# A change to a kernel

A Trainium2 kernel in raw Bass. Each change is traced through the code before it is run; then its result is given, and at the end why.

## The inputs

From the reference program:

~~~python
kernel_name = 'mk_prb_d1_jaxref_r8_8176f8'
_drawn_inputs = setup_inputs
def setup_inputs(seed: int=0):
    np.random.seed(seed)
    _w = jnp.asarray
    def _L0_attn_setup():
        import jax, jax.numpy as jnp
        import numpy as np
        B, S, D, H, DH = (4, 256, 128, 16, 64)
        SCALE = 1.0 / DH ** 0.5
        LN_EPS = 1e-05
        def _layer_norm(x, gamma, beta):
            mu = jnp.mean(x, axis=-1, keepdims=True)
            var = jnp.mean(jnp.square(x - mu), axis=-1, keepdims=True)
            return gamma * (x - mu) * jax.lax.rsqrt(var + LN_EPS) + beta
        key = jax.random.key(seed)
        ks = jax.random.split(key, 5)
        h = jax.random.normal(ks[0], (B, S, D), dtype=jnp.float32)
        Wq = SCALE * jax.random.normal(ks[1], (D, H * DH), dtype=jnp.float32)
        Wk = SCALE * jax.random.normal(ks[2], (D, H * DH), dtype=jnp.float32)
        Wv = SCALE * jax.random.normal(ks[3], (D, H * DH), dtype=jnp.float32)
        Wo = SCALE * jax.random.normal(ks[4], (H * DH, D), dtype=jnp.float32)
        gamma = jnp.ones((D,), dtype=jnp.float32)
        beta = jnp.zeros((D,), dtype=jnp.float32)
        return {'h': h, 'Wq': Wq, 'Wk': Wk, 'Wv': Wv, 'Wo': Wo, 'gamma': gamma, 'beta': beta}
    _L0_attn_in = _L0_attn_setup()
    def _L0_ffn_setup():
        import jax, jax.numpy as jnp
        import numpy as np
        D_MODEL, D_FF, N_EXPERTS, TOP_K = (128, 256, 8, 2)
        B, S = (2, 256)
        key = jax.random.key(seed)
        ks = jax.random.split(key, 6)
        sd = 1.0 / np.sqrt(D_MODEL)
        sf = 1.0 / np.sqrt(D_FF)
        return {'x': jax.random.normal(ks[0], (B, S, D_MODEL), jnp.float32), 'router_w': jax.random.normal(ks[1], (N_EXPERTS, D_MODEL), jnp.float32) * sd, 'gate_w': jax.random.normal(ks[2], (N_EXPERTS, D_MODEL, D_FF), jnp.float32) * sd, 'gate_b': jnp.zeros((N_EXPERTS, D_FF), jnp.float32), 'up_w': jax.random.normal(ks[3], (N_EXPERTS, D_MODEL, D_FF), jnp.float32) * sd, 'up_b': jnp.zeros((N_EXPERTS, D_FF), jnp.float32), 'down_w': jax.random.normal(ks[4], (N_EXPERTS, D_FF, D_MODEL), jnp.float32) * sf, 'down_b': jnp.zeros((N_EXPERTS, D_MODEL), jnp.float32)}
    _L0_ffn_in = _L0_ffn_setup()
    _d = {'L0_attn_h': _L0_attn_in['h'], 'L0_attn_Wq': _L0_attn_in['Wq'], 'L0_attn_Wk': _L0_attn_in['Wk'], 'L0_attn_Wv': _L0_attn_in['Wv'], 'L0_attn_Wo': _L0_attn_in['Wo'], 'L0_attn_gamma': _L0_attn_in['gamma'], 'L0_attn_beta': _L0_attn_in['beta'], 'L0_ffn_router_w': _L0_ffn_in['router_w'], 'L0_ffn_gate_w': _L0_ffn_in['gate_w'], 'L0_ffn_gate_b': _L0_ffn_in['gate_b'], 'L0_ffn_up_w': _L0_ffn_in['up_w'], 'L0_ffn_up_b': _L0_ffn_in['up_b'], 'L0_ffn_down_w': _L0_ffn_in['down_w'], 'L0_ffn_down_b': _L0_ffn_in['down_b']}
    _x0 = _d['L0_attn_h']
    _d['L0_attn_h'] = jax.random.normal(jax.random.fold_in(jax.random.key(seed), 1), (4, 512, 128), dtype=_x0.dtype)
    del _x0
    return _d
def setup_inputs(seed=0):
    import zlib
    import numpy as np
    out = dict(_drawn_inputs(seed))
    spreads = {'L0_attn_gamma': (1.0, 0.2),
     'L0_attn_beta': (0.0, 0.1),
     'L0_ffn_gate_b': (0.0, 0.339),
     'L0_ffn_up_b': (0.0, 0.336),
     'L0_ffn_down_b': (0.0, 0.1)}
    factors = {}
    for name, (base, spread) in spreads.items():
        noise = np.random.default_rng([zlib.crc32(name.encode()), seed]).standard_normal(out[name].shape)
        drawn = base * np.exp(spread * noise) if base else spread * noise
        out[name] = jnp.asarray(drawn.astype(out[name].dtype))
    for name, factor in factors.items():
        out[name] = (out[name] * factor).astype(out[name].dtype)
    return out
~~~

## The kernel

This version passes the check below. Parts that the changes do not touch are left out, as marked.

~~~python
from contextlib import ExitStack
import concourse.bass as bass
from concourse import mybir
ALU = mybir.AluOpType
ACT = mybir.ActivationFunctionType
AX = mybir.AxisListType
F32 = mybir.dt.float32
F32R = mybir.dt.float32r
P = 128
B, S, D = 4, 512, 128
T = B * S
NT = T // P
TB = S // P
DH = 64
NP = 8
E = 8
F = 256
NF = F // P
EPS = 1e-5
SCALE = DH ** -0.5
def layer_kernel(nc: bass.Bass, x, wq, wk, wv, wo, gamma, beta, router_w,
# ... lines 22 to 24 left out
    with ExitStack() as ctx:
        def sb(name, shape, dt=F32):
            return ctx.enter_context(nc.sbuf_tensor(name, shape, dt))
        def sem(name):
            return ctx.enter_context(nc.semaphore(name))
        ident = sb("ident", [P, P])
        ones = sb("ones", [P, P])
        ones_r = sb("ones_r", [P, P], F32R)
        pick = sb("pick", [P, TB])
        rest = sb("rest", [P, NT, D])
        xn = sb("xn", [P, NT, D])
        xt_hi = sb("xt_hi", [P, T], F32R)
        xt_lo = sb("xt_lo", [P, T], F32R)
        gb = sb("gb", [P, 2, D])
        prob = sb("prob", [P, NT, E])
        above = sb("above", [P, NT, E, E])[:, :, :, :]
        rank = sb("rank", [P, NT, E])[:, :, :]
        biast = sb("biast", [P, 2, E * NF])
        bias_now = sb("bias_now", [P, 2, 2, NF])
        down_bias = sb("down_bias", [E, D])
        small = sb("small", [P, 8, NT])
        stats = sb("stats", [P, NT, 6])
        mv = sb("mv", [P, NT, 2])
        stats2 = sb("stats2", [P, NT, 6])
        mv2 = sb("mv2", [P, NT, 2])
        rows = sb("rows", [P, 2, D])
        grow = sb("grow", [1, 2, D])
        rw_hi = sb("rw_hi", [P, E], F32R)
        rw_lo = sb("rw_lo", [P, E], F32R)
        wqk_hi = sb("wqk_hi", [P, 2, NP * P], F32R)
        wqk_lo = sb("wqk_lo", [P, 2, NP * P], F32R)
        wv_hi = sb("wv_hi", [P, NP * P], F32R)
        wv_lo = sb("wv_lo", [P, NP * P], F32R)
        wo_sb = sb("wo_sb", [P, NP, D])
        v_now = sb("v_now", [P, TB, NP * P])
# ... lines 60 to 64 left out
        q_top = sb("q_top", [P, 2, P])
# ... lines 66 to 75 left out
        wd = [sb(f"wd{i}", [P, NF, D])[:, :, :] for i in range(2)]
        hid = [sb(f"hid{i}", [P, NF, S])[:, :, :] for i in range(2)]
        gated = [sb(f"gated{c}", [P, S])[:, :] for c in range(NF)]
        probt = sb("probt", [E, S])[:, :]
        raw = probs[:, 1, :, :, :].rearrange("p k h s -> p (k h s)")
        wqk = raw[:, 0:2 * NP * P].rearrange("p (a n) -> p a n", a=2)
        wv_in = raw[:, 2 * NP * P:3 * NP * P]
        bias_rows, router_rows = rows[0:2 * E * NF, 0, :], rows[0:E, 1, :]
        psum = ctx.enter_context(nc.psum_tensor("psum", [P, 8, 512], F32))
        sc_bank, mx_bank = 0, 4
        v_bank = k_bank = 6
        q_bank = 7
        o_psum = psum[:, 6, :]
# ... lines 89 to 94 stand in the diff
        rows_loaded = sem("rows_loaded")
        wqk_loaded = sem("wqk_loaded")
        wo_loaded = sem("wo_loaded")
        const_made = sem("const_made")
        pick_made = sem("pick_made")
        wv_rounded = sem("wv_rounded")
        wv_split = sem("wv_split")
        wqk_rounded = sem("wqk_rounded")
        w_split = sem("w_split")
# ... lines 104 to 109 stand in the diff
        xt_hi_ready = sem("xt_hi_ready")
        xt_lo_ready = sem("xt_lo_ready")
        rows_turned = sem("rows_turned")
        rows_kept = sem("rows_kept")
        logits_ready = sem("logits_ready")
        logits_kept = sem("logits_kept")
        v_ready = sem("v_ready")
        v_kept = sem("v_kept")
# ... lines 118 to 128 left out
        top_scores = sem("top_scores")
        top_ready = sem("top_ready")
# ... lines 131 to 160 left out
        UNITS = NP * B
        LAST = UNITS - 1
        def slice_of(u):
            if u == 0:
                return None
            b, j = (u - 1) // NP, (u - 1) % NP
            if j < TB:
                return (TB * b + j, 1) if b else None
            return (TB * (b + 1) + j - TB, 0) if b + 1 < B else None
        def slices_before(u):
# ... lines 171 to 177 stand in the diff
        @block.tensor
        def _(pe):
            def turn(b, bank):
                for k in range(TB):
                    pe.wait_ge(xn_ready, TB * b + k + 1)
                    mm = pe.transpose(psum[:, bank, P * k:P * k + P], xn[:, TB * b + k, :], ident[:, :])
                mm.then_inc(xt_turned, 1)
# ... lines 185 to 194 stand in the diff
                cols, tok = slice(512 * half, 512 * half + 512), slice(P * t, P * t + P)
                o = psum[:, bank, :]
                pe.matmul(o, xt_hi[:, tok], wv_hi[:, cols], start=True, stop=False)
                pe.matmul(o, xt_hi[:, tok], wv_lo[:, cols], start=False, stop=False)
                pe.matmul(o, xt_lo[:, tok], wv_hi[:, cols], start=False, stop=True).then_inc(v_ready, 1)
            def route_logits(b, bank):
                pe.wait_ge(xt_lo_ready, b + 1)
                for t in range(TB * b, TB * b + TB):
                    at = E * (t % TB)
                    o, tok = psum[:, bank, at:at + E], slice(P * t, P * t + P)
                    pe.matmul(o, xt_hi[:, tok], rw_hi[:, :], start=True, stop=False)
                    pe.matmul(o, xt_hi[:, tok], rw_lo[:, :], start=False, stop=False)
                    mm = pe.matmul(o, xt_lo[:, tok], rw_hi[:, :], start=False, stop=True)
                mm.then_inc(logits_ready, 1)
            def project(u):
                b, pair = u // NP, u % NP
                tok, cols = slice(S * b, S * b + S), slice(P * pair, P * pair + P)
                if pair == 0:
                    pe.wait_ge(xt_lo_ready, b + 1)
# ... lines 214 to 217 left out
                for which, bank in ((1, k_bank), (0, q_bank)):
                    o = psum[:, bank, :]
# ... lines 220 to 226 left out
            def scores_for_max(u, qt):
# ... lines 228 to 232 left out
                for h in range(2):
                    of = slice(DH * h, DH * h + DH)
                    mm = pe.matmul(psum[:, mx_bank + h, :], q_hi[of, par, P * qt:P * qt + P], k_hi[of, par, :],
                                   start=True, stop=True)
                mm.then_inc(top_scores, 1)
            def turn_max(u):
                pe.wait_ge(top_ready, 4 * u + 4)
                pe.transpose(turned, q_top[:, u % 2, :], ident[:, :]).then_inc(top_turned, 1)
            def scores(u, kt):
                par, keys = u % 2, slice(P * kt, P * kt + P)
                for n, (of_k, of_q) in enumerate(((k_hi, q_hi), (k_lo, q_hi), (k_hi, q_lo))):
                    for h in range(2):
                        of = slice(DH * h, DH * h + DH)
                        pe.matmul(psum[:, sc_bank + 2 * (kt % 2) + h, :], of_k[of, par, keys], of_q[of, par, :],
                                  start=(n == 0), stop=False)
            def scores_shift(u, kt):
                for h in range(2):
                    of = slice(DH * h, DH * h + DH)
                    mm = pe.matmul(psum[:, sc_bank + 2 * (kt % 2) + h, :], ones_r[of, :], shift[of, u % 2, :],
                                   start=False, stop=True)
                mm.then_inc(scores_ready, 1)
            def values(u, kt):
                pair, par = u % NP, u % 2
                for h in range(2):
                    at = P * pair + DH * h
                    mm = pe.matmul(o_psum[DH * h:DH * h + DH, :], v_now[:, kt, at:at + DH],
                                   probs[:, par, kt, h, :], start=(kt == 0), stop=(kt == TB - 1))
                if kt == TB - 1:
                    mm.then_inc(pv_done, 1)
            def denominators(u):
# ... lines 263 to 265 left out
                for h in range(2):
                    mm = pe.matmul(den_psum[DH * h:DH * h + DH, :], ones[:, 0:DH], psums[:, u % 2, h, :],
                                   start=True, stop=True)
                mm.then_inc(den_ready, 1)
            def last_denominators():
                pe.wait_ge(part_sums, 2 * LAST + 1)
                pe.wait_ge(inv_ready, 2 * LAST)
                for h in range(2):
                    parts = (psums[:, LAST % 2, h, :], probs[:, LAST % 2, 2, h, :], probs[:, LAST % 2, 3, h, :])
                    for i, part in enumerate(parts):
                        mm = pe.matmul(den_psum[DH * h:DH * h + DH, :], ones[:, 0:DH], part,
                                       start=(i == 0), stop=(i == len(parts) - 1))
                mm.then_inc(den_ready, 1)
            def output_share(u):
                pe.wait_ge(o_ready, u + 1)
                bank = share_bank(u)
                for t in range(TB):
                    mm = pe.matmul(psum[:, bank, P * t:P * t + P], o_norm[:, P * t:P * t + P],
                                   wo_sb[:, u % NP, :], start=True, stop=True)
                mm.then_inc(wo_ready, 1)
            def unit(u):
                more = u + 1 < UNITS
                pe.wait_ge(lo_ready, 2 * u + 2)
                pe.wait_ge(*((probs_ready, 4 * u - 1) if u else (v_kept, 2 * TB)))
                scores(u, 0)
                if u:
                    pe.wait_ge(probs_ready, 4 * u)
                scores(u, 1)
# ... lines 294 to 303 stand in the diff
                if slice_of(u):
                    project_v(*slice_of(u), v_bank)
                if more:
                    pe.wait_ge(lo_ready, 2 * u + 4)
                if u >= 2:
                    output_share(u - 2)
                if more:
                    scores_for_max(u + 1, 1)
                if u >= 1:
                    pe.wait_ge(v_kept, max(slices_before(u + 1), v_needed(u - 1)))
# ... lines 314 to 322 left out
                scores_shift(u, 2)
                pe.wait_ge(probs_ready, 4 * u + 2)
                scores(u, 3)
                scores_shift(u, 3)
                if more:
                    scores_for_max(u + 1, 3)
                if u + 2 < UNITS:
# ... lines 330 to 339 stand in the diff
                for k in range(TB):
                    mm = pe.transpose(psum[0:E, probt_bank, P * k:P * k + P], prob[:, TB * b + k, :], ident[:, :])
                mm.then_inc(probt_turned, 1)
            def routed_bias(b):
                pe.wait_ge(probt_kept, b + 1)
                if b:
                    pe.wait_ge(bias_kept, b)
                for k in range(TB):
                    mm = pe.matmul(psum[:, probt_bank + 1, P * k:P * k + P], probt[:, P * k:P * k + P],
                                   down_bias[:, :], start=True, stop=True)
                mm.then_inc(bias_ready, 1)
            def gate_up(e, par, blk, c, first):
                step = 8 * e + 2 * blk + c
                if not (first and blk == 0):
                    pe.wait_ge(hid_ready, step - 1)
                tok, f = slice(S * blk, S * blk + S), slice(P * c, P * c + P)
                for which in range(2):
                    o = psum[:, gate_bank + 2 * c + which, :]
                    pe.matmul(o, w_hi[par][:, which, f], xt_hi[:, tok], start=True, stop=False)
                    pe.matmul(o, w_lo[par][:, which, f], xt_hi[:, tok], start=False, stop=False)
                    mm = pe.matmul(o, w_hi[par][:, which, f], xt_lo[:, tok], start=False, stop=True)
                mm.then_inc(gate_ready, 1)
            def down(e, par, blk, first):
# ... lines 363 to 366 left out
                for t in range(TB):
                    for c in range(NF):
                        mm = pe.matmul(psum[:, down_bank + blk % 2, P * t:P * t + P],
                                       hid[blk % 2][:, c, P * t:P * t + P], wd[par][:, c, :],
                                       start=(c == 0), stop=(c == NF - 1))
                mm.then_inc(down_ready, 1)
            def expert(e, par, first):
                pe.wait_ge(w_parted, 2 * e + 2)
                for blk in range(B):
                    for c in range(NF):
                        gate_up(e, par, blk, c, first)
                    if blk:
                        down(e, par, blk - 1, first)
# ... lines 380 to 401 stand in the diff
            for u in range(UNITS):
                unit(u)
            pe.wait_ge(o_copied, LAST)
            pe.wait_ge(probs_ready, 4 * LAST + 4)
            for kt in range(TB):
                values(LAST, kt)
            last_denominators()
# ... lines 409 to 418 left out
            for blk in range(2, B):
                for c in range(NF):
# ... lines 421 to 426 left out
            for blk in range(B):
                for c in range(NF):
                    gate_up(1, 1, blk, c, False)
                turn_prob(blk)
                down(*((1, 1, blk - 1) if blk else (0, 0, B - 1)), False)
                routed_bias(blk)
            with pe.Fori(1, E // 2) as twice:
                for par in range(2):
                    expert(2 * twice + par, par, False)
# ... lines 436 to 441 stand in the diff
            def copy_xt(b, bank):
                act.wait_ge(xt_turned, b + 1)
                act.activation(xt_hi[:, S * b:S * b + S], psum[:, bank, :], ACT.Copy).then_inc(xt_hi_ready, 1)
            def keep_v(n, t, half, bank):
                act.wait_ge(v_ready, n + 1)
                act.activation(v_now[:, t % TB, 512 * half:512 * half + 512], psum[:, bank, :], ACT.Copy)\
                   .then_inc(v_kept, 1)
            def keep_logits(b, bank):
                act.wait_ge(logits_ready, b + 1)
                act.activation(prob[:, TB * b:TB * b + TB, :].rearrange("p t e -> p (t e)"),
                               psum[:, bank, 0:TB * E], ACT.Copy).then_inc(logits_kept, 1)
            def upper(u):
                par = u % 2
                act.wait_ge(qk_ready, 2 * u + 1)
                act.activation(k_hi[:, par, :], psum[:, k_bank, :], ACT.Copy).then_inc(hi_ready, 1)
                act.wait_ge(qk_ready, 2 * u + 2)
                act.activation(q_hi[:, par, :], psum[:, q_bank, :], ACT.Copy).then_inc(hi_ready, 1)
# ... lines 459 to 461 left out
            def guess_inverse(u):
                act.wait_ge(den_ready, u + 1)
                act.activation(guess[:, :], den_psum, ACT.Ln).then_inc(log_ready, 1)
                act.wait_ge(log_ready, u + 1)
                act.activation(guess[:, :], guess[:, :], ACT.Exp, scale=-1.0).then_inc(guess_ready, 1)
            def copy_share(u):
# ... lines 468 to 470 left out
                act.activation(share[:, :], psum[:, share_bank(u), :], ACT.Copy).then_inc(share_copied, 1)
            def exponent(u, kt):
                act.wait_ge(scores_ready, 4 * u + kt + 1)
                bank = sc_bank + 2 * (kt % 2)
                act.activation(probs[:, u % 2, kt, :, :], psum[:, bank:bank + 2, :], ACT.Exp, scale=SCALE)\
                   .then_inc(probs_ready, 1)
            def unit(u):
                if u >= 2:
                    act.wait_ge(sums_ready, u - 1)
                if u == LAST:
                    act.wait_ge(shifted, 1)
                    act.activation(prob[:, :, :], prob[:, :, :], ACT.Exp).then_inc(exp_ready, 1)
# ... lines 483 to 485 left out
                if slice_of(u):
                    keep_v(slices_before(u), *slice_of(u), v_bank)
                exponent(u, 1)
                if u >= 2:
                    copy_share(u - 2)
                if u >= 1:
                    copy_output(u - 1)
                    guess_inverse(u - 1)
                exponent(u, 2)
# ... lines 495 to 504 stand in the diff
                if not (isinstance(e, int) and e == 0 and blk == 0):
                    act.wait_ge(hid_ready, step - 1)
                act.activation(gated[c], psum[:, gate_bank + 2 * c, :], ACT.Silu,
                               bias=bias_now[:, par, 0, c:c + 1]).then_inc(silu_ready, 1)
            def expert(e, par):
                act.wait_ge(bias_set, e + 1)
                for blk in range(B):
# ... lines 512 to 536 stand in the diff
                unit(u)
            copy_output(LAST)
            guess_inverse(LAST)
            copy_share(LAST - 1)
            act.wait_ge(bias_set, 1)
            for blk in range(B):
                for c in range(NF):
# ... lines 544 to 547 left out
            for blk in range(B):
                for c in range(NF):
# ... lines 550 to 553 left out
                act.activation(probt, psum[0:E, probt_bank, :], ACT.Copy).then_inc(probt_kept, 1)
                if blk == 2:
                    act.wait_ge(base_var, 1)
                    act.activation(small[:, 1, :], small[:, 0, :], ACT.Sqrt).then_inc(base_root, 1)
            with act.Fori(1, E // 2) as twice:
# ... lines 559 to 561 left out
        def _(dve):
            step = 0
            def variances(b):
                nonlocal step
                dve.wait_ge(x_loaded[b], 16)
                for t in range(TB * b, TB * b + TB):
                    dve.bn_stats(stats[:, t, :], rest[:, t, :]).then_inc(stat_step, 1)
                step += TB
                dve.wait_ge(stat_step, step)
                for t in range(TB * b, TB * b + TB):
                    dve.bn_aggr(mv[:, t, :], stats[:, t, :]).then_inc(stat_step, 1)
                step += TB
                dve.wait_ge(stat_step, step)
                g = slice(TB * b, TB * b + TB)
                dve.tensor_scalar(small[:, 0, g], mv[:, g, 1], EPS, None, ALU.add).then_inc(var_ready, 1)
# ... lines 577 to 600 stand in the diff
                dve.tensor_reduce(small[:, 4, :], prob[:, :, :], AX.X, ALU.max).then_inc(route_step, 1)
                dve.wait_ge(route_step, 1)
                top = small[:, 4, :].unsqueeze(2).to_broadcast([P, NT, E])
                dve.tensor_tensor(prob[:, :, :], prob[:, :, :], top, ALU.subtract).then_inc(shifted, 1)
            inv = small[:, 6, :].unsqueeze(2).to_broadcast([P, NT, E])
            def route_softmax():
                dve.wait_ge(exp_ready, 1)
                dve.tensor_reduce(small[:, 5, :], prob[:, :, :], AX.X, ALU.add).then_inc(route_step, 1)
                dve.wait_ge(route_step, 2)
                dve.reciprocal(small[:, 6, :], small[:, 5, :]).then_inc(route_step, 1)
                dve.wait_ge(route_step, 3)
                dve.tensor_tensor(prob[:, :, :], prob[:, :, :], inv, ALU.mult).then_inc(route_step, 1)
            def route_compare():
                dve.wait_ge(route_step, 4)
                for k in range(E):
                    for lo, hi, op in ((0, k + 1, ALU.is_gt), (k + 1, E, ALU.is_ge)):
                        if hi > lo:
                            other = prob[:, :, k:k + 1].to_broadcast([P, NT, hi - lo])
                            dve.tensor_tensor(above[:, :, lo:hi, k], other, prob[:, :, lo:hi], op)\
                               .then_inc(route_step, 1)
            compared = 4 + 2 * E - 1
            def route_rank():
                dve.wait_ge(route_step, compared)
                dve.tensor_reduce(rank, above, AX.X, ALU.add).then_inc(route_step, 1)
            def route_weights():
                dve.wait_ge(route_step, compared + 1)
                dve.scalar_tensor_tensor(out=prob[:, :, :], in0=rank, scalar=2.0, in1=prob[:, :, :],
                                         op0=ALU.is_lt, op1=ALU.mult).then_inc(route_step, 1)
                dve.wait_ge(route_step, compared + 2)
                dve.tensor_reduce(small[:, 5, :], prob[:, :, :], AX.X, ALU.add).then_inc(route_step, 1)
                dve.wait_ge(route_step, compared + 3)
                dve.tensor_scalar(small[:, 5, :], small[:, 5, :], 1e-9, None, ALU.add).then_inc(route_step, 1)
                dve.wait_ge(route_step, compared + 4)
                dve.reciprocal(small[:, 6, :], small[:, 5, :]).then_inc(route_step, 1)
                dve.wait_ge(route_step, compared + 5)
                dve.tensor_tensor(prob[:, :, :], prob[:, :, :], inv, ALU.mult).then_inc(prob_ready, 1)
            def add_routed_bias(b):
                dve.wait_ge(bias_ready, b + 1)
                dve.wait_ge(y_added, TB * b + TB)
                part = rest[:, TB * b:TB * b + TB, :].rearrange("p t d -> p (t d)")
                dve.tensor_tensor(part, psum[:, probt_bank + 1, :], part, ALU.add).then_inc(bias_kept, 1)
            def lower(u):
                par = u % 2
                dve.wait_ge(hi_ready, 2 * u + 1)
                dve.tensor_tensor(k_lo[:, par, :], psum[:, k_bank, :], k_hi[:, par, :].bitcast(F32), ALU.subtract)\
                   .then_inc(lo_ready, 1)
                dve.wait_ge(hi_ready, 2 * u + 2)
                dve.tensor_tensor(q_lo[:, par, :], psum[:, q_bank, :], q_hi[:, par, :].bitcast(F32), ALU.subtract)\
                   .then_inc(lo_ready, 1)
            def maximum(u, qt):
                dve.wait_ge(top_scores, 4 * u + qt + 1)
                tops = q_top[:, u % 2, :].rearrange("p (h t) -> p h t", h=2)
                dve.tensor_reduce(tops[:, :, qt], psum[:, mx_bank:mx_bank + 2, :], AX.X, ALU.max).then_inc(top_ready, 1)
            def set_shift(u):
                dve.wait_ge(top_turned, u + 1)
                dve.tensor_tensor(shift[:, u % 2, :].rearrange("p (t q) -> p t q", t=TB),
                                  turned.unsqueeze(1).to_broadcast([P, TB, P]),
                                  pick[:, :].unsqueeze(2).to_broadcast([P, TB, P]), ALU.mult).then_inc(shift_ready, 1)
            def invert(u):
# ... lines 660 to 662 left out
                dve.tensor_tensor(inv_den[:, :], den_psum, guess[:, :], ALU.mult).then_inc(inv_ready, 1)
            def invert_more(u):
                dve.wait_ge(inv_ready, 2 * u + 1)
                dve.scalar_tensor_tensor(out=inv_den[:, :], in0=inv_den[:, :], scalar=2.0, in1=guess[:, :],
                                         op0=ALU.subtract, op1=ALU.mult).then_inc(inv_ready, 1)
            def unit(u):
                more = u + 1 < UNITS
                if u == LAST:
                    route_shift()
                    route_softmax()
                    route_compare()
# ... lines 674 to 681 stand in the diff
                    invert(u - 1)
                if u == LAST:
                    route_rank()
                    route_weights()
                if more:
                    maximum(u + 1, 3)
                if u >= 1:
                    invert_more(u - 1)
                if more:
# ... lines 691 to 698 stand in the diff
                dve.tensor_scalar(bias_now[:, par, :, :], biast[:, :, bass.ds(NF * e, NF)], 0.0, None, ALU.add)\
                   .then_inc(bias_set, 1)
                dve.wait_ge(bias_set, e + 1)
            def multiply(e, par, blk, c):
                step = 8 * e + 2 * blk + c
                dve.wait_ge(silu_ready, step + 1)
                if not (isinstance(e, int) and e == 0 and blk < 2):
                    dve.wait_ge(down_ready, 4 * e + blk - 1)
                dve.scalar_tensor_tensor(out=hid[blk % 2][:, c, :], in0=psum[:, gate_bank + 2 * c + 1, :],
                                         scalar=bias_now[:, par, 1, c:c + 1], in1=gated[c], op0=ALU.add, op1=ALU.mult)\
                   .then_inc(hid_ready, 1)
            def add_expert(e, blk, first=False):
# ... lines 711 to 714 left out
                for k in range(TB):
# ... lines 716 to 718 left out
                    dve.scalar_tensor_tensor(out=rest[:, t, :], in0=psum[:, down_bank + blk % 2, P * k:P * k + P],
                                             scalar=prob[:, t, bass.ds(e, 1)], in1=rest[:, t, :],
                                             op0=ALU.mult, op1=ALU.add).then_inc(y_added, 1)
            def expert(e, par, between=None):
                set_bias(e, par)
                for blk in range(B):
                    for c in range(NF):
# ... lines 726 to 732 left out
            def base_variances(b, done):
                g = slice(TB * b, TB * b + TB)
                dve.wait_ge(added, NP * b + NP)
                for t in range(TB * b, TB * b + TB):
                    dve.bn_stats(stats2[:, t, :], xn[:, t, :]).then_inc(base_step, 1)
# ... lines 738 to 740 left out
                dve.wait_ge(base_step, done + 2 * TB)
                return done + 2 * TB
            variances(0)
            roots(slice(0, TB), 1)
            norm(0)
            dve.wait_ge(wqk_loaded, 32)
            dve.tensor_copy(wqk_hi[:, :, 0:2 * P], wqk[:, :, 0:2 * P]).then_inc(w_split, 1)
# ... lines 748 to 766 stand in the diff
            dve.wait_ge(prob_ready, 1)
            set_bias(0, 0)
            invert(LAST)
            invert_more(LAST)
            done = 0
            for blk in range(B):
                for c in range(NF):
# ... lines 774 to 778 left out
            def between(blk):
# ... lines 780 to 783 left out
                if blk == 1:
                    dve.tensor_scalar(small[:, 0, :], mv2[:, :, 1], EPS, None, ALU.add).then_inc(base_var, 1)
                if blk == 3:
                    dve.wait_ge(base_root, 1)
                    done = reciprocal_root(dve, small, slice(0, NT), base_step, done)
            expert(1, 1, between)
            with dve.Fori(1, E // 2) as twice:
# ... lines 791 to 793 left out
            for b in range(B):
                if b == B - 1:
                    add_expert(E - 1, b)
                g = slice(TB * b, TB * b + TB)
                dve.wait_ge(y_added, 4 * (4 * (E - 1) + b) + TB)
                dve.tensor_tensor(xn[:, g, :], xn[:, g, :], rest[:, g, :], ALU.add).then_inc(out_ready, 1)
        @block.gpsimd
        def _(pool):
            def normalise(u):
# ... lines 803 to 806 left out
                pool.tensor_tensor(o_norm[:, :], o_raw[:, u % 2, :], inv_den[:, :], ALU.mult).then_inc(o_ready, 1)
            def add_share(u):
                b = u // NP
# ... lines 810 to 812 left out
                total = xn[:, TB * b:TB * b + TB, :].rearrange("p t d -> p (t d)")
                pool.tensor_tensor(total, total, share[:, :], ALU.subtract).then_inc(added, 1)
            def first_sums(u):
# ... lines 816 to 819 left out
                pool.tensor_tensor(psums[:, par, :, :], probs[:, par, 0, :, :], probs[:, par, 1, :, :], ALU.add)\
                    .then_inc(part_sums, 1)
            def other_sums(u):
# ... lines 823 to 826 left out
                pool.tensor_tensor(psums[:, 2, :, :], probs[:, par, 2, :, :], probs[:, par, 3, :, :], ALU.add)\
                    .then_inc(part_sums, 1)
                pool.wait_ge(part_sums, 2 * u + 2)
                pool.tensor_tensor(psums[:, par, :, :], psums[:, par, :, :], psums[:, 2, :, :], ALU.add)\
# ... lines 831 to 839 left out
            def split(twice, par, first):
# ... lines 841 to 844 left out
                pool.tensor_tensor(w_hi[par], w_in[par], ones[:, 0:1].unsqueeze(2).to_broadcast([P, 2, F]), ALU.mult)\
                    .then_inc(w_parted, 1)
                pool.wait_ge(w_parted, 2 * e + 1)
                pool.tensor_tensor(w_lo[par], w_in[par], w_hi[par].bitcast(F32), ALU.subtract).then_inc(w_parted, 1)
            pool.memset(ident[:, :], 0.0).then_inc(const_made, 1)
            pool.memset(ones[:, :], 1.0).then_inc(const_made, 1)
            pool.wait_ge(const_made, 2)
            pool.affine_select(out=ident[:, :], in_=ident[:, :], compare_op=ALU.not_equal, fill=1.0,
                               base=0, pattern=[[-1, P]], channel_multiplier=1).then_inc(const_made, 1)
            pool.memset(ones_r[:, :].bitcast(F32), 1.0).then_inc(const_made, 1)
            pool.memset(q_top[:, :, :], 0.0).then_inc(const_made, 1)
            pool.wait_ge(const_made, 5)
# ... lines 857 to 862 stand in the diff
                pool.tensor_tensor(wv_lo[:, cols], wv_in[:, cols], wv_hi[:, cols].bitcast(F32), ALU.subtract)\
                    .then_inc(wv_split, 1)
            pool.wait_ge(wqk_rounded, 1)
            pool.tensor_tensor(wqk_lo[:, :, 2 * P:], wqk[:, :, 2 * P:], wqk_hi[:, :, 2 * P:].bitcast(F32), ALU.subtract)\
                .then_inc(w_split_all, 1)
            split(0, 0, True)
            for u in range(UNITS):
# ... lines 870 to 875 left out
            with pool.Fori(1, E // 2) as twice:
                for par in range(2):
                    split(twice, par, False)
            pool.wait_ge(base_step, 2 * NT + 5)
            for n, (by, op) in enumerate(((mv2[:, :, 0:1], ALU.subtract), (small[:, 2, :].unsqueeze(2), ALU.mult),
                                          (gb[:, 0:1, :], ALU.mult), (gb[:, 1:2, :], ALU.add))):
                if n:
                    pool.wait_ge(normed, n)
                pool.tensor_tensor(xn[:, :, :], xn[:, :, :], by.to_broadcast([P, NT, D]), op).then_inc(normed, 1)
        @block.sync
        def _(sp):
# ... lines 887 to 893 left out
            sp.dma_start(rest[:, 0:TB, :], xr[:, 0:TB, :]).then_inc(x_loaded[0], 16)
            sp.dma_start(wqk[:, 0, :], wq).then_inc(wqk_loaded, 16)
            sp.dma_start(wqk[:, 1, :], wk).then_inc(wqk_loaded, 16)
            sp.dma_start(rows[0:E * NF, 0, :], gate_b.rearrange("e (c p) -> (e c) p", p=P))\
              .then_inc(rows_loaded, 16)
            sp.dma_start(rows[E * NF:2 * E * NF, 0, :], up_b.rearrange("e (c p) -> (e c) p", p=P))\
              .then_inc(rows_loaded, 16)
            sp.dma_start(router_rows, router_w).then_inc(rows_loaded, 16)
            sp.dma_start(grow[:, 0, :], gamma.rearrange("(a n) -> a n", a=1)).then_inc(rows_loaded, 16)
            sp.dma_start(grow[:, 1, :], beta.rearrange("(a n) -> a n", a=1)).then_inc(rows_loaded, 16)
            sp.dma_start(down_bias[:, :], down_b).then_inc(rows_loaded, 16)
            for b in range(1, B):
                sp.dma_start(rest[:, TB * b:TB * b + TB, :], xr[:, TB * b:TB * b + TB, :])\
# ... lines 907 to 910 left out
            with sp.Fori(1, E // 2) as twice:
# ... lines 912 to 916 left out
            for b in range(B):
                sp.wait_ge(out_ready, b + 1)
                sp.dma_start(outr[:, TB * b:TB * b + TB, :], xn[:, TB * b:TB * b + TB, :]).then_inc(stored, 16)
            sp.wait_ge(stored, 16 * B)
def reciprocal_root(dve, small, g, stat_step, step):
    dve.reciprocal(small[:, 2, g], small[:, 1, g]).then_inc(stat_step, 1)
    dve.wait_ge(stat_step, step + 1)
    dve.tensor_tensor(small[:, 3, g], small[:, 2, g], small[:, 2, g], ALU.mult).then_inc(stat_step, 1)
    dve.wait_ge(stat_step, step + 2)
    dve.tensor_tensor(small[:, 3, g], small[:, 3, g], small[:, 0, g], ALU.mult).then_inc(stat_step, 1)
    dve.wait_ge(stat_step, step + 3)
    dve.tensor_scalar(small[:, 3, g], small[:, 3, g], -0.5, 1.5, ALU.mult, ALU.add).then_inc(stat_step, 1)
    dve.wait_ge(stat_step, step + 4)
    dve.tensor_tensor(small[:, 2, g], small[:, 2, g], small[:, 3, g], ALU.mult).then_inc(stat_step, 1)
    dve.wait_ge(stat_step, step + 5)
    return step + 5
# ... lines 933 to 954 left out
~~~

## The check

Each version is built for the chip and then run in the instruction-level simulator with its race detector on. The run must end, and the outputs must be finite and agree with the reference within bounds. A version can fail by a data race, a semaphore race, a deadlock, NaN or inf, wrong values, a read of memory that it has not written, or a refusal by the build. The simulator fills memory that was never written with NaN and refuses most reads of bytes that still belong to an earlier tile.

## Change 1, to the kernel above

~~~diff
--- before.py
+++ after.py
@@ -89,6 +89,7 @@
         den_psum = psum[:, 7, :]
         turned = psum[:, mx_bank, 0:P]
         turn_bank = 5
+        rows_bank = 3
         gate_bank, down_bank, probt_bank = 0, 4, 6
         x_loaded = [sem(f"x_loaded{b}") for b in range(B)]
         wv_loaded = sem("wv_loaded")
@@ -104,6 +105,7 @@
         w_split_all = sem("w_split_all")
         stat_step = sem("stat_step")
         var_ready = sem("var_ready")
+        var_log = sem("var_log")
         root_ready = sem("root_ready")
         xn_ready = sem("xn_ready")
         xt_turned = sem("xt_turned")
@@ -171,7 +173,7 @@
             return 2 * TB + sum(slice_of(i) is not None for i in range(u))
         def v_needed(u):
             b, pair = u // NP, u % NP
-            return NP * b + (2 * TB if pair >= TB else TB)
+            return NP * b + (2 * TB if pair >= TB or b == 0 else TB)
         def share_bank(u):
             return 7 if u < LAST - 1 else 6
         block = ctx.enter_context(nc.Block())
@@ -185,10 +187,10 @@
             def turn_rows():
                 pe.wait_ge(rows_loaded, 96)
                 n = 2 * E * NF
-                pe.transpose(psum[:, mx_bank, 0:n], bias_rows, ident[0:n, 0:n])
-                pe.transpose(psum[:, mx_bank, 64:64 + E], router_rows, ident[0:E, 0:E])
+                pe.transpose(psum[:, rows_bank, 0:n], bias_rows, ident[0:n, 0:n])
+                pe.transpose(psum[:, rows_bank, 64:64 + E], router_rows, ident[0:E, 0:E])
                 for a in range(2):
-                    mm = pe.matmul(psum[:, mx_bank, 128 + D * a:128 + D * a + D], ones[0:1, :], grow[:, a, :],
+                    mm = pe.matmul(psum[:, rows_bank, 128 + D * a:128 + D * a + D], ones[0:1, :], grow[:, a, :],
                                    start=True, stop=True)
                 mm.then_inc(rows_turned, 1)
             def project_v(t, half, bank):
@@ -294,10 +296,10 @@
                 pe.wait_ge(shift_ready, u + 1)
                 scores_shift(u, 0)
                 scores_shift(u, 1)
-                if 2 <= u <= 4:
-                    pe.wait_ge(xt_lo_ready, u)
-                if u == 0 or 5 <= u <= 7:
-                    pe.wait_ge(logits_kept, u - 3 if u else 1)
+                if 3 <= u <= 5:
+                    pe.wait_ge(xt_lo_ready, u - 1)
+                if u == 0 or 6 <= u <= 8:
+                    pe.wait_ge(logits_kept, u - 4 if u else 1)
                 if more:
                     scores_for_max(u + 1, 0)
                     pe.wait_ge(lo_ready, 2 * u + 3)
@@ -330,10 +332,10 @@
                     project(u + 2)
                 if more:
                     turn_max(u + 1)
-                if 1 <= u <= 3:
-                    turn(u, turn_bank)
-                if 4 <= u <= 6:
-                    route_logits(u - 3, turn_bank)
+                if 2 <= u <= 4:
+                    turn(u - 1, turn_bank)
+                if 5 <= u <= 7:
+                    route_logits(u - 4, turn_bank)
             def turn_prob(b):
                 if b:
                     pe.wait_ge(probt_kept, b)
@@ -380,22 +382,20 @@
                     elif not first:
                         down(e - 1, 1 - par, B - 1, False)
             pe.wait_ge(const_made, 3)
+            turn_rows()
             turn(0, turn_bank)
-            turn_rows()
-            pe.wait_ge(wv_split, 1)
-            pe.wait_ge(xt_lo_ready, 1)
-            for t in range(2):
-                project_v(t, 0, t)
-            pe.wait_ge(rows_kept, 4)
             project(0)
-            for t in range(2, TB):
-                project_v(t, 0, t)
             for t in range(TB):
                 scores_for_max(0, t)
                 if t == 0:
                     pe.wait_ge(wv_split, 2)
-                pe.wait_ge(v_kept, t + 1)
-                project_v(t, 1, t)
+                for half in range(2):
+                    n = 2 * t + half
+                    if n == rows_bank:
+                        pe.wait_ge(rows_kept, 4)
+                    if n >= 4:
+                        pe.wait_ge(v_kept, n - 3)
+                    project_v(t, half, n % 4)
             turn_max(0)
             project(1)
             route_logits(0, turn_bank)
@@ -436,6 +436,11 @@
             down(E - 1, 1, B - 1, False)
         @block.scalar
         def _(act):
+            def inverse_root(g, n):
+                act.wait_ge(var_ready, n)
+                act.activation(small[:, 1, g], small[:, 0, g], ACT.Ln).then_inc(var_log, 1)
+                act.wait_ge(var_log, 1 if n == 1 else 2)
+                act.activation(small[:, 2, g], small[:, 1, g], ACT.Exp, scale=-0.5).then_inc(root_ready, 1)
             def round_wv(half):
                 cols = slice(512 * half, 512 * half + 512)
                 act.activation(wv_hi[:, cols], wv_in[:, cols], ACT.Copy).then_inc(wv_rounded, 1)
@@ -495,10 +500,12 @@
                 exponent(u, 3)
                 if u + 2 < UNITS:
                     upper(u + 2)
-                if 1 <= u <= 3:
-                    copy_xt(u, turn_bank)
-                if 4 <= u <= 6:
-                    keep_logits(u - 3, turn_bank)
+                if 2 <= u <= 4:
+                    copy_xt(u - 1, turn_bank)
+                if 5 <= u <= 7:
+                    keep_logits(u - 4, turn_bank)
+                if u == 1:
+                    inverse_root(slice(TB, NT), 4)
             def gate(e, par, blk, c):
                 step = 8 * e + 2 * blk + c
                 act.wait_ge(gate_ready, step + 1)
@@ -512,25 +519,17 @@
                     for c in range(NF):
                         gate(e, par, blk, c)
             act.dma_start(wv_in, wv).then_inc(wv_loaded, 16)
-            act.preload_act_table_set("sqrt_and_others")
-            act.wait_ge(var_ready, 1)
-            act.activation(small[:, 1, 0:TB], small[:, 0, 0:TB], ACT.Sqrt).then_inc(root_ready, 1)
+            act.preload_act_table_set("natural_log_exp_and_others")
+            inverse_root(slice(0, TB), 1)
             act.wait_ge(wv_loaded, 16)
             round_wv(0)
             round_wv(1)
             copy_xt(0, turn_bank)
+            upper(0)
             act.wait_ge(wqk_loaded, 32)
             act.activation(wqk_hi[:, :, 2 * P:], wqk[:, :, 2 * P:], ACT.Copy).then_inc(wqk_rounded, 1)
-            for t in range(2):
-                keep_v(t, t, 0, t)
-            upper(0)
-            for t in range(2, TB):
-                keep_v(t, t, 0, t)
-            for t in range(TB):
-                keep_v(TB + t, t, 1, t)
-            act.wait_ge(var_ready, 4)
-            act.activation(small[:, 1, TB:NT], small[:, 0, TB:NT], ACT.Sqrt).then_inc(root_ready, 1)
-            act.preload_act_table_set("natural_log_exp_and_others")
+            for n in range(2 * TB):
+                keep_v(n, n // 2, n % 2, n % 4)
             upper(1)
             keep_logits(0, turn_bank)
             for u in range(UNITS):
@@ -577,24 +576,33 @@
             def roots(g, n):
                 nonlocal step
                 dve.wait_ge(root_ready, n)
-                step = reciprocal_root(dve, small, g, stat_step, step)
+                for out, a, b in ((3, 2, 2), (3, 3, 0), (3, None, None), (2, 2, 3)):
+                    if a is None:
+                        dve.tensor_scalar(small[:, 3, g], small[:, 3, g], -0.5, 1.5, ALU.mult, ALU.add)\
+                           .then_inc(stat_step, 1)
+                    else:
+                        dve.tensor_tensor(small[:, out, g], small[:, a, g], small[:, b, g], ALU.mult)\
+                           .then_inc(stat_step, 1)
+                    step += 1
+                    dve.wait_ge(stat_step, step)
             def norm(b):
                 for t in range(TB * b, TB * b + TB):
-                    dve.tensor_scalar(xn[:, t, :], rest[:, t, :], mv[:, t, 0:1], small[:, 2, t:t + 1],
-                                      ALU.subtract, ALU.mult).then_inc(xn_ready, 1)
+                    dve.scalar_tensor_tensor(out=xn[:, t, :], in0=rest[:, t, :], scalar=mv[:, t, 0:1],
+                                             in1=small[:, 2, t:t + 1].to_broadcast([P, D]),
+                                             op0=ALU.subtract, op1=ALU.mult).then_inc(xn_ready, 1)
             def lower_xt(b, bank):
                 dve.wait_ge(xt_hi_ready, b + 1)
                 dve.tensor_tensor(xt_lo[:, S * b:S * b + S], psum[:, bank, :],
                                   xt_hi[:, S * b:S * b + S].bitcast(F32), ALU.subtract).then_inc(xt_lo_ready, 1)
             def keep_rows():
                 dve.wait_ge(rows_turned, 1)
-                dve.tensor_copy(biast[:, :, :].rearrange("p a n -> p (a n)"), psum[:, mx_bank, 0:2 * E * NF])\
+                dve.tensor_copy(biast[:, :, :].rearrange("p a n -> p (a n)"), psum[:, rows_bank, 0:2 * E * NF])\
                    .then_inc(rows_kept, 1)
-                dve.tensor_copy(rw_hi[:, :], psum[:, mx_bank, 64:64 + E]).then_inc(rows_kept, 1)
-                dve.tensor_copy(gb[:, :, :].rearrange("p a n -> p (a n)"), psum[:, mx_bank, 128:128 + 2 * D])\
+                dve.tensor_copy(rw_hi[:, :], psum[:, rows_bank, 64:64 + E]).then_inc(rows_kept, 1)
+                dve.tensor_copy(gb[:, :, :].rearrange("p a n -> p (a n)"), psum[:, rows_bank, 128:128 + 2 * D])\
                    .then_inc(rows_kept, 1)
                 dve.wait_ge(rows_kept, 3)
-                dve.tensor_tensor(rw_lo[:, :], psum[:, mx_bank, 64:64 + E], rw_hi[:, :].bitcast(F32), ALU.subtract)\
+                dve.tensor_tensor(rw_lo[:, :], psum[:, rows_bank, 64:64 + E], rw_hi[:, :].bitcast(F32), ALU.subtract)\
                    .then_inc(rows_kept, 1)
             def route_shift():
                 dve.wait_ge(logits_kept, B)
@@ -674,8 +682,15 @@
                 if more:
                     maximum(u + 1, 0)
                     maximum(u + 1, 1)
-                if u < 3:
-                    norm(u + 1)
+                if u == 0:
+                    variances(1)
+                    variances(2)
+                if u == 1:
+                    variances(3)
+                if u == 2:
+                    roots(slice(TB, NT), 2)
+                if 2 <= u <= 4:
+                    norm(u - 1)
                 if more:
                     maximum(u + 1, 2)
                 if u >= 1:
@@ -691,8 +706,8 @@
                     set_shift(u + 1)
                 if u + 2 < UNITS:
                     lower(u + 2)
-                if 1 <= u <= 3:
-                    lower_xt(u, turn_bank)
+                if 2 <= u <= 4:
+                    lower_xt(u - 1, turn_bank)
             def set_bias(e, par):
                 if not isinstance(e, int) or e:
                     dve.wait_ge(silu_ready, 8 * e)
@@ -748,19 +763,13 @@
             dve.wait_ge(w_split, 1)
             dve.tensor_tensor(wqk_lo[:, :, 0:2 * P], wqk[:, :, 0:2 * P], wqk_hi[:, :, 0:2 * P].bitcast(F32),
                               ALU.subtract).then_inc(w_split, 1)
+            keep_rows()
             lower_xt(0, turn_bank)
-            keep_rows()
-            variances(1)
             lower(0)
-            maximum(0, 0)
-            variances(2)
-            maximum(0, 1)
-            variances(3)
-            maximum(0, 2)
-            maximum(0, 3)
+            for t in range(TB):
+                maximum(0, t)
             dve.wait_ge(pick_made, 2)
             set_shift(0)
-            roots(slice(TB, NT), 2)
             lower(1)
             for u in range(UNITS):
                 unit(u)
@@ -857,6 +866,7 @@
             pool.tensor_tensor(pick[:, :], ident[:, 0:TB], ident[:, DH:DH + TB], ALU.add).then_inc(pick_made, 1)
             pool.wait_ge(pick_made, 1)
             pool.tensor_scalar(pick[:, :], pick[:, :], -1.0, None, ALU.mult).then_inc(pick_made, 1)
+            pool.wait_ge(xn_ready, TB)
             for half in range(2):
                 cols = slice(512 * half, 512 * half + 512)
                 pool.wait_ge(wv_rounded, half + 1)
~~~

### Trace

1. Hunks in diff order:
 - `rows_bank = 3`, semaphore `var_log`, and `v_needed` with `or b == 0`.
 - `turn_rows` moves from bank 4 to bank 3.
 - PE unit waits on `xt_lo_ready` and `logits_kept` shift one unit; `turn`/`route_logits` shift with them.
 - PE prologue: `turn_rows` goes first, then `turn(0)`, `project(0)`, and the eight V slices interleaved by half over banks 0-3.
 - Act: `inverse_root` (Ln, then Exp); `copy_xt`/`keep_logits` shift; the prologue is reordered with one table set.
 - DVE: `roots` is a 4-step Newton pass, `norm` uses `scalar_tensor_tensor`, `keep_rows` reads bank 3, variances and norms move into units 0-4.
 - Pool: a wait `xn_ready >= TB` before splitting wv.

2. Bank 3 in the prologue. PE writes it in `turn_rows` after `rows_loaded` 96. The operands `ident` and `ones` are covered by `const_made` 3: the wait of 2 on pool covers both memsets, and the third increment is the `affine_select`. DVE reads bank 3 after `rows_turned`. Does PE overwrite it early? The slice loop gives n=0 bank 0, n=1 bank 1, n=2 bank 2, n=3 bank 3, and at n=3 `pe.wait_ge(rows_kept, 4)` stands first. All four DVE instructions have then completed. The Trainium skill's PSUM page makes two engines in one bank a collision; here that wait separates them. Four single-shot outputs share the bank at disjoint columns (0:32, 64:72, 128:384) and none accumulates across instructions, so clearing the written bits does no harm.

3. Reuse of banks 0-3. n=4 waits `v_kept` 1 and takes bank 0; n=7 waits 4 and takes bank 3. Act runs `keep_v(n, n // 2, n % 2, n % 4)`, which waits `v_ready` n+1 and writes `v_now[:, n//2, half]`. For n=5: PE has t=2, half=1, bank 1; act has t=2, half 1, bank 1. They match. Unit 0's `scores` waits `v_kept` 2*TB = 8, so the banks are free by then.

4. `v_needed`. In the new order half 0 of tile 3 is n=6, so count 4 no longer means all first halves. With `b == 0` the value is 8. For b=1, pair 0, the value is 8+4=12; slices 9 to 12 are tiles 4-7 half 0 from units 5-8, since `slice_of` still begins at u=5. `slices_before` still starts from 8. Consistent.

5. Removed waits. `wv_split` 1 is gone, yet every `project_v` now follows `wv_split` 2. `xt_lo_ready` 1 is gone from the prologue, but `project(0)` has pair 0 and waits `xt_lo_ready, b + 1`, and it precedes everything using xt. The early `rows_kept` 4 protected bank 4 and `rw_hi`/`rw_lo`: bank 4 no longer holds rows, and `route_logits(0)` comes after the n=3 wait.

6. Bank 5 in the prologue. `turn(0, 5)` is read by act and then DVE; `scores_for_max(0,0)` writes banks 4 and 5 after the `xt_lo_ready` 1 wait in `project(0)`. That semaphore follows both readers, because `lower_xt` waits `xt_hi_ready`. `route_logits(0)` follows `turn_max(0)`, which waits `top_ready` 4.

7. Can the prologue lock?
 - DVE: variances(0), `roots` waiting `root_ready` 1, norm(0), wqk split, `keep_rows`, `lower_xt(0)`, `lower(0)`, maxima.
 - Act: `inverse_root` after `var_ready` 1, two wv roundings, `copy_xt(0)`, `upper(0)`, wqk rounding, `keep_v`.
 - PE: `turn_rows` needs only DMA and constants; `turn(0)` needs norm(0).
 - Pool: waits norm(0), then `wv_rounded`.
 `upper(0)` now precedes `wqk_rounded`; would `project(0)` need that rounding? Its weight waits are in lines 214 to 217, left out. The columns of pairs 0 and 1 (0:2P) are written by DVE under `w_split`, and only 2P onward come from act and pool, so the data do not need it. PE at n=4 waits `v_kept` 1: act gets there after `upper(0)`, whose `project(0)` PE has already issued. No cycle in the printed lines.

8. `inverse_root` values. The Ln reads `small[:,0]`, the Exp with scale -0.5 reads `small[:,1]` after `var_log` 1 or 2; only two calls occur, so the counts are exact. Result: (var+eps)^-0.5. `roots`: s3 = y*y, s3 = s3*var, s3 = 1.5-0.5*s3, y = y*s3, each followed by a `stat_step` wait. That is the Newton step. The ScalarE page puts both functions in `natural_log_exp_and_others`. Copies are filler in every set.

9. `norm`: (rest - mean) * rstd. `in1` is a [P,1] view broadcast to [P,128], the scalar a [P,1] pointer, all starting at partition 0 in SBUF, so quadrants agree. The last `stat_step` wait precedes it, closing the stale-scalar hazard. `reciprocal_root` remains for the final norm on `base_step`, so pool's 2*NT+5 stands.

10. Does `stat_step` stay in count? variances(0) gives 8, roots 12, variances(1) 20, (2) 28, (3) 36, roots 40. One engine increments and `nonlocal step` follows the issue order.

11. Late roots. DVE unit 1 runs variances(3), raising `var_ready` to 4. Act at the end of unit 1 waits 4, after exponent(1,3) and `upper(3)`. DVE unit 2 waits `root_ready` 2. Does variances(3) need that late act work? Before it stand unit 0 and maxima (2,0) and (2,1), whose keys come from `upper(2)` in act's unit 0. No cycle. Row slices 0:TB and TB:NT are disjoint.

12. Shifted transposes. u=2: norm(1) brings `xn_ready` to 8, PE `turn(1)` after `turn_max(3)`, act `copy_xt(1)`, DVE `lower_xt(1)`. u=3: PE waits `xt_lo_ready` 2 before `scores_for_max(4,0)` rewrites bank 5. u=4: `turn(3)`; u=5 waits 4. u=5: `route_logits(1)`; u=6 waits `logits_kept` 2. u=7: `route_logits(3)`; u=8 waits 4. Every bank-5 user has its release.

13. First uses of the later batches. `project_v(4,0)` is at u=5, after u=3's wait for 2. `project(8)` is issued at u=6 and waits `xt_lo_ready` 2. Batch 2's first slice is at u=13. `add_share` touches batch 1 of xn only from u=8, long after `turn(1)`.

14. wqk and wv staging lies in `probs[:,1]`, first overwritten by exponent(1,0). wv readers end before `wv_split` 2, which PE awaits. The wqk tail is read by pool until `w_split_all`; the PE wait for it is not printed, but pairs 2 on need it at `project(2)` in unit 0, before unit 1's scores.

15. Weighing: no fault is found. The riskiest new access is V slice n=3 into bank 3 over the rows, closed by `pe.wait_ge(rows_kept, 4)`. What doubt remains sits in the omitted waits of `project` and `scores_for_max`. The forecast is a pass.

Verdict before the run: it passes the check (chance of passing: 90 in 100).

### Result

The version failed with a data race.

~~~text
RaceCondition: Single-core race (core 0)
WRITE(q_top) without proper synchronization with prior op WRITE(q_top) which is Pool instruction #10, but this WRITE is only synchronized with Pool instructions through #8.
Prior Instruction I-5801 :  PL Memset out=[dt.float32@q_top_set:[[256, 128], [1, 256]]] mode=Const constant=0  update:S[const_made]++1
Current Instruction I-4421 : DVE TensorReduce wait:S[top_scores]>=1 out=[dt.float32@q_top_set:[[256, 128], [64, 2]]] in=[dt.float32@psum_set+2048:[[4096, 128], [512, 2], [1, 512]]] op=AluOpType.max axis=AxisListType.X  update:S[top_ready]++1
~~~

## Trying a fix

The message sets DVE's `maximum(0, 0)`, which writes `q_top` after `top_scores` 1, against Pool instruction #10, the memset of `q_top` that raises `const_made` to 5. DVE is ordered only behind Pool #8. That fits the `affine_select`, two instructions earlier, which PE awaits with `pe.wait_ge(const_made, 3)`. Before the change PE waited for `wv_split` 1 ahead of `project(0)`, and Pool reaches that split only after `pool.wait_ge(const_made, 5)`. The change deleted that wait; the remaining `wv_split` 2 wait comes after `scores_for_max(0, 0)` has been issued. A late memset could erase the maxima. DVE's `pick_made` 2 wait follows the loop. A repair has to put the memset before the first maximum: DVE, the writer, waits for `const_made` 5 there. `ones_r` is still covered by `wv_split` 2.

~~~diff
--- before.py
+++ after.py
@@ -767,4 +767,5 @@
             lower_xt(0, turn_bank)
             lower(0)
+            dve.wait_ge(const_made, 5)
             for t in range(TB):
                 maximum(0, t)
~~~

All five printed increments of `const_made` are counted, so both writes of `q_top` are ordered, and PE's transpose inherits the order through `top_ready`. Pool makes these constants without waiting for DVE, so the new wait adds no cycle. The remaining risk is a second ordering that the removed `wv_split` 1 or `xt_lo_ready` wait supplied, or one in left-out lines of `project`. The printed lines show none, so a pass is expected. Chance of passing: 87 in 100.

The patched version passed the check.

The pass confirms that the `q_top` memset was the missing order, and the check found no second fault behind it; the patched version was not run on a chip. The patch cures the fault with one wait and keeps the whole change. DVE gives up only maxima taken before Pool's constants are made. PE's `pe.wait_ge(const_made, 3)` raised to 5, or `dve.wait_ge(pick_made, 2)` placed before the loop, would also order the writes.

## Why change 1 failed

The Trainium skill's overview page makes engines independent processors that synchronize only through semaphores, and calls unsynced access to one memory a real hazard. Before the change, the order reached DVE from Pool through PE, by a wait that names only the weights. A chip is exposed: a late memset would erase maxima. How often that timing would occur is not run; the memset is early, and the DVE write comes after DMA loads and matmuls.

The trace in hindsight. Step 5 was incomplete where it counted. It said "`wv_split` 1 is gone, yet every `project_v` now follows `wv_split` 2", and so judged the wait only by the weights it names. It did not ask what else that wait carried: everything Pool finished before it, initial memsets included.

The printed PE loop shows `scores_for_max(0, t)` ahead of `wv_split` 2 when t is 0, and the DVE block shows `maximum(0, t)` ahead of `pick_made`, so neither later wait could stand in.

Step 7 reduced Pool to "waits norm(0), then `wv_rounded`" and so passed over the memsets; step 6 followed bank 5, but no step asked who first writes `q_top`. Step 15's choice of riskiest access was therefore wrong. The bank 3 checks in steps 2 and 3 agree with the code, and the patched version passed with them unchanged.

To carry over. When a reordering removes or delays a cross-engine wait, list every earlier instruction of the signalling engine that it ordered, initial memsets included, and find another order before the first conflicting access to each of those buffers by an engine that relied on the wait, directly or through a third engine.
